# A change to a kernel

A Trainium2 kernel in raw Bass. Each change is traced through the code before it is run; then its result is given, and at the end why.

## The inputs

From the reference program:

~~~python
kernel_name = 'mk_dlrm_tower_d1_rec_r8_0fd68d'
~~~

The reference program's inputs, by name, type and shape:

~~~text
dense_ctx: float32 [512, 16]
ids: int32 [512, 32]
tbl_0: float32 [1000, 64]
tbl_1: float32 [1000, 64]
tbl_2: float32 [1000, 64]
tbl_3: float32 [12500, 64]
tbl_4: float32 [125000, 64]
tbl_5: float32 [12500, 64]
tbl_6: float32 [12500, 64]
tbl_7: float32 [1250, 64]
tbl_8: float32 [12500, 64]
tbl_9: float32 [12500, 64]
tbl_10: float32 [12500, 64]
tbl_11: float32 [12500, 64]
tbl_12: float32 [12500, 64]
tbl_13: float32 [12500, 64]
tbl_14: float32 [125000, 64]
tbl_15: float32 [1000, 64]
tbl_16: float32 [1000, 64]
tbl_17: float32 [12500, 64]
tbl_18: float32 [1250, 64]
tbl_19: float32 [12500, 64]
tbl_20: float32 [1250, 64]
tbl_21: float32 [12500, 64]
tbl_22: float32 [12500, 64]
tbl_23: float32 [1250, 64]
tbl_24: float32 [12500, 64]
tbl_25: float32 [1000, 64]
tbl_26: float32 [1000, 64]
tbl_27: float32 [1000, 64]
tbl_28: float32 [1000, 64]
tbl_29: float32 [1000, 64]
tbl_30: float32 [12500, 64]
tbl_31: float32 [12500, 64]
W_top1: float32 [512, 512]
b_top1: float32 [512]
W_top2: float32 [512, 256]
b_top2: float32 [256]
W_top3: float32 [256, 1]
L0_rec_kernel: float32 [64, 496, 64]
~~~

## The kernel

This version passes the check below.

~~~python
import concourse.bass as bass
from concourse import mybir
from contextlib import ExitStack
F32 = mybir.dt.float32
F32R = mybir.dt.float32r
I32 = mybir.dt.int32
MULT = mybir.AluOpType.mult
ADD = mybir.AluOpType.add
SUB = mybir.AluOpType.subtract
IS_EQUAL = mybir.AluOpType.is_equal
NOT_EQUAL = mybir.AluOpType.not_equal
COPY = mybir.ActivationFunctionType.Copy
RELU = mybir.ActivationFunctionType.Relu
P = 128
FEATURES, EMB, BATCH = 32, 64, 512
BTILES = BATCH // P
COUPLES = FEATURES // 2
TABLE_ROWS = (1000, 1000, 1000, 12500, 125000, 12500, 12500, 1250, 12500, 12500, 12500, 12500, 12500, 12500,
              125000, 1000, 1000, 12500, 1250, 12500, 1250, 12500, 12500, 1250, 12500, 1000, 1000, 1000, 1000,
              1000, 12500, 12500)
DUPLICATED = 12
HOT_COUPLES = (0, 2)
GATHERED = tuple(k for k in range(COUPLES) if k not in HOT_COUPLES)
EARLY_FEATURES = [j for j in range(DUPLICATED) if j // 2 in GATHERED]
ITEMS = [("feature", j) for j in EARLY_FEATURES] + [("couple", k) for k in GATHERED if 2 * k >= DUPLICATED]
HOT = 2 * len(HOT_COUPLES)
HOT_ROWS = 1000
HOT_CHUNKS = 8
HOT_PARTS = HOT_ROWS // HOT_CHUNKS
HOT_FEATURES = [n for n in range(FEATURES) if TABLE_ROWS[n] == HOT_ROWS][:HOT]
COLD_FEATURES = [n for n in range(FEATURES) if n not in HOT_FEATURES]
ORDER = [HOT_FEATURES[2 * HOT_COUPLES.index(k) + h] if k in HOT_COUPLES else
         COLD_FEATURES[2 * GATHERED.index(k) + h] for k in range(COUPLES) for h in range(2)]
TILES = [(j, m) for j in range(1, FEATURES) for m in range((j + 1) // 2)]
NTILES = len(TILES)
ROUND = 4
ROUNDS = NTILES // ROUND
STEPS = NTILES // 2
CHUNK = 16
CHUNKS = NTILES // CHUNK
CHUNK_ROUNDS = CHUNK // ROUND
BLOCK_ROUNDS = P // (2 * ROUND)
BLOCKS = ROUNDS // BLOCK_ROUNDS
STRIP = 32
PAIRS = FEATURES * (FEATURES - 1) // 2
DENSE = 16
H1, H2 = 512, 256
H1T, H2T = H1 // P, H2 // P
AHEAD, EARLY, HOT_AHEAD = 12, 4, 8
HOT_LEAD = 1
TABLE_SLOTS = 4
X_SLOTS = 4
M_SLOTS = 6
HOT_SLOTS = 4
K_SLOTS = 3
PROD_SLOTS = 4
BIL_SLOTS = 3
def first_tile(j):
    return j // 2 * ((j + 1) // 2)
def item_step(n):
    kind, i = ITEMS[n]
    j = i if kind == "feature" else 2 * i
    last = i if kind == "feature" else 2 * i + 1
    slot_free = -(-first_tile(max(0, last - M_SLOTS + 1)) // 2)
    ahead = max(0, first_tile(j) - (EARLY if kind == "feature" else AHEAD)) // 2
    return max(slot_free, ahead, item_step(n - 1) + 1 if n else 0)
def items_of(k):
    return [n for n, (kind, i) in enumerate(ITEMS) if (i // 2 if kind == "feature" else i) == k]
def copies_before(n):
    return sum(kind == "couple" for kind, _ in ITEMS[:n])
def hot_step(k):
    return max(0, first_tile(2 * k) - HOT_AHEAD) // 2
def position(f):
    return 2 * HOT_COUPLES[f // 2] + f % 2
def chunk_round(q):
    return max(0, CHUNK_ROUNDS * q - 5)
def high_round(q):
    return max(q > 1, chunk_round(q) - 3)
def z_row(tile, second):
    r = tile // ROUND
    return r // BLOCK_ROUNDS, STRIP * (tile % ROUND) + 2 * (r % BLOCK_ROUNDS) + second
def build(nc, ids, ids_hot, tables, kpairs, dense_rows, w1, b1, w2, b2, w3, out):
    items_at, hot_at, chunks_at, high_at = {}, {}, {}, {}
    for n in range(len(ITEMS)):
        items_at.setdefault(item_step(n), []).append(n)
    for k in HOT_COUPLES:
        hot_at.setdefault(hot_step(k), []).append(k)
    for q in range(CHUNKS):
        chunks_at.setdefault(chunk_round(q), []).append(q)
        high_at.setdefault(high_round(q), []).append(q)
    uses = []
    for g in range(STEPS):
        uses += [("hot", k) for k in hot_at.get(g, [])] + [("tiles", g)]
    bil_slot = {use: n % BIL_SLOTS for n, use in enumerate(uses)}
    before = {use: uses[n - BIL_SLOTS] for n, use in enumerate(uses) if n >= BIL_SLOTS}
    ctx = ExitStack()
    with ctx:
        def sb(name, shape, dt=F32):
            return ctx.enter_context(nc.sbuf_tensor(name, shape, dt))
        def sem(name):
            return ctx.enter_context(nc.semaphore(name))
        ids_sb = sb("ids_sb", [P, BTILES, FEATURES], I32)
        x_rows = sb("x_rows", [P, X_SLOTS, BTILES, 2 * EMB])
        hot_row = sb("hot_row", [P, HOT_CHUNKS])
        hot_table = sb("hot_table", [P, TABLE_SLOTS, HOT_CHUNKS, 2, EMB], F32R)
        one_hot = sb("one_hot", [P, HOT_SLOTS, BATCH], F32R)
        ident = sb("ident", [P, P])
        x_t = sb("x_t", [P, COUPLES, BATCH])
        x_split = sb("x_split", [P, 2, 2, BATCH], F32R)
        moving = sb("moving", [P, M_SLOTS, 2, BATCH], F32R)
        k_raw = sb("k_raw", [P, 2, CHUNK // 2 * P])
        k_split = sb("k_split", [P, 2, 2, CHUNK // 2 * P], F32R)
        k_st = sb("k_st", [P, K_SLOTS, CHUNK, P], F32R)
        prod = sb("prod", [P, PROD_SLOTS, 2, BATCH])
        pick = sb("pick", [P, 2 * STRIP - 2])
        late = sb("late", [P, 3, BLOCKS, BATCH])
        z_t = late[:, 0, :, :]
        dense_sb = late[:, 1, :, :]
        w1_sb = late[:, 2, :, :]
        b1_sb = sb("b1_sb", [P, H1T])
        w2_sb = sb("w2_sb", [P, H1T, H2])
        b2_sb = sb("b2_sb", [P, H2T])
        w3_sb = sb("w3_sb", [P, H2T])
        y_sb = sb("y_sb", [1, BATCH])
        early = late[:, :, :, :].rearrange("p a b n -> p (a b) n")
        hot_ids = early[:, 0:HOT, :].bitcast(I32)
        hot_raw = early[:, HOT:2 * HOT, :].rearrange("p f (c e) -> p f c e", e=EMB)
        h2_t = prod[:, 0, :, :]
        h1_t = prod[:, 1:3, :, :].rearrange("p a b n -> p (a b) n")
        bil = ctx.enter_context(nc.psum_tensor("bil", [P, BIL_SLOTS, 2, BATCH], F32))
        z_ps = ctx.enter_context(nc.psum_tensor("z_ps", [P, BATCH], F32))
        t_ps = ctx.enter_context(nc.psum_tensor("t_ps", [P, BATCH], F32))
        ids_in = sem("ids_in")
        weights_in = sem("weights_in")
        zeroed = sem("zeroed")
        pick_zeroed = sem("pick_zeroed")
        ident_ready = sem("ident_ready")
        pick_ready = sem("pick_ready")
        gathered = [[sem(f"gathered{i}_{h}") for h in range(2)] for i in range(X_SLOTS)]
        rows_numbered = sem("rows_numbered")
        hot_in = [sem(f"hot_in{f}") for f in range(HOT)]
        hot_high = sem("hot_high")
        hot_low = sem("hot_low")
        hot_made = sem("hot_made")
        hot_used = sem("hot_used")
        hot_added = sem("hot_added")
        hot_ready = sem("hot_ready")
        transposed = sem("transposed")
        x_high = sem("x_high")
        x_low = sem("x_low")
        x_ready = sem("x_ready")
        x_copied = sem("x_copied")
        k_in = [sem(f"k_in{i}") for i in range(2)]
        k_high = sem("k_high")
        k_low = sem("k_low")
        k_placed = [sem(f"k_placed{i}") for i in range(K_SLOTS)]
        bil_done = sem("bil_done")
        prod_done = sem("prod_done")
        summed = sem("summed")
        z_copied = sem("z_copied")
        h1_sum = sem("h1_sum")
        h1_ready = sem("h1_ready")
        h2_sum = sem("h2_sum")
        h2_ready = sem("h2_ready")
        y_sum = sem("y_sum")
        y_ready = sem("y_ready")
        y_out = sem("y_out")
        block = ctx.enter_context(nc.Block())
        @block.gpsimd
        def _(pool):
            pool.wait_ge(zeroed, 1)
            nc.gpsimd.affine_select(out=ident[:, :], in_=ident[:, :], compare_op=NOT_EQUAL, fill=1.0,
                                    base=0, pattern=[[-1, P]], channel_multiplier=1).then_inc(ident_ready, 1)
            nc.gpsimd.iota(hot_row[0:HOT_PARTS, :], pattern=[[1, HOT_CHUNKS]], base=0,
                           channel_multiplier=HOT_CHUNKS,
                           allow_small_or_imprecise_dtypes=True).then_inc(rows_numbered, 1)
            pool.wait_ge(ids_in, 16)
            for n, k in enumerate(GATHERED):
                if n >= X_SLOTS:
                    pool.wait_ge(transposed, items_of(GATHERED[n - X_SLOTS])[-1] + 1)
                for half in range(2):
                    for c in range(BTILES):
                        nc.gpsimd.indirect_dma_start(
                            x_rows[:, n % X_SLOTS, c, half * EMB:(half + 1) * EMB], None, tables[2 * k + half],
                            bass.IndirectOffsetOnAxis(ap=ids_sb[:, c, 2 * k + half:2 * k + half + 1], axis=0),
                        ).then_inc(gathered[n % X_SLOTS][half], 16)
        @block.sync
        def _(sp):
            sp.dma_start(ids_sb[:, :, :], ids).then_inc(ids_in, 16)
            def load_hot(f):
                sp.dma_start(hot_ids[0:HOT_PARTS, f, :],
                             ids_hot[f:f + 1, :].broadcast_to([HOT_PARTS, BATCH])).then_inc(hot_in[f], 16)
                sp.dma_start(hot_raw[0:HOT_PARTS, f, :, :],
                             tables[position(f)].rearrange("(p c) e -> p c e", c=HOT_CHUNKS)).then_inc(hot_in[f], 16)
            for f in range(HOT):
                load_hot(f)
                if f == 1:
                    sp.dma_start(k_raw[:, 0, :], kpairs[0, :, :]).then_inc(k_in[0], 16)
            sp.dma_start(k_raw[:, 1, :], kpairs[1, :, :]).then_inc(k_in[1], 16)
            half = CHUNK // 2
            for q in range(CHUNKS):
                if q == K_SLOTS:
                    sp.wait_ge(hot_low, HOT)
                    sp.wait_ge(hot_made, HOT_CHUNKS * HOT)
                    for dst, src in ((dense_sb, dense_rows), (w1_sb, w1), (b1_sb[:, :], b1),
                                     (w2_sb[:, :, :], w2), (b2_sb[:, :], b2), (w3_sb[:, :], w3)):
                        sp.dma_start(dst, src).then_inc(weights_in, 16)
                sp.wait_ge(k_high, q + 1)
                sp.wait_ge(k_low, q + 1)
                if q + 2 < CHUNKS:
                    sp.dma_start(k_raw[:, q % 2, :], kpairs[q + 2, :, :]).then_inc(k_in[q % 2], 16)
                if q >= K_SLOTS:
                    sp.wait_ge(bil_done, (q - K_SLOTS + 1) * CHUNK // 2)
                for tiles in range(2):
                    for part in range(2):
                        sp.dma_start(
                            k_st[part * EMB:(part + 1) * EMB, q % K_SLOTS, tiles * half:(tiles + 1) * half, :].bitcast(F32),
                            k_split[tiles * EMB:(tiles + 1) * EMB, q % 2, part, :].bitcast(F32).rearrange(
                                "p (t n) -> p t n", t=half),
                        ).then_inc(k_placed[q % K_SLOTS], 16)
            sp.wait_ge(y_ready, 1)
            sp.dma_start(out, y_sb[:, :]).then_inc(y_out, 16)
            sp.wait_ge(y_out, 16)
        @block.scalar
        def _(act):
            def split_k(q):
                act.wait_ge(k_in[q % 2], 16 * (q // 2 + 1))
                if q >= 2:
                    act.wait_ge(k_placed[(q - 2) % K_SLOTS], 64 * ((q - 2) // K_SLOTS + 1))
                nc.scalar.activation(k_split[:, q % 2, 0, :], k_raw[:, q % 2, :], COPY).then_inc(k_high, 1)
            def split_table(f):
                act.wait_ge(hot_in[f], 32)
                if f >= TABLE_SLOTS:
                    act.wait_ge(hot_used, HOT_CHUNKS * (f - TABLE_SLOTS + 1))
                nc.scalar.activation(hot_table[0:HOT_PARTS, f % TABLE_SLOTS, :, 0, :], hot_raw[0:HOT_PARTS, f, :, :],
                                     COPY).then_inc(hot_high, 1)
            def wait_for_slot(j):
                last = j - M_SLOTS
                if last >= 0 and first_tile(last + 1) > 0:
                    act.wait_ge(bil_done, (first_tile(last + 1) - 1) // 2 + 1)
                if last >= 0 and last // 2 in HOT_COUPLES:
                    act.wait_ge(hot_added, 2 * HOT_COUPLES.index(last // 2) + last % 2 + 1)
            def prepare_hot(f):
                j = position(f)
                slot = bil_slot["hot", j // 2]
                act.wait_ge(hot_used, HOT_CHUNKS * (f + 1))
                wait_for_slot(j)
                for part in range(2):
                    for copy in range(2):
                        last = nc.scalar.activation(
                            moving[copy * EMB:(copy + 1) * EMB, j % M_SLOTS, part, :],
                            bil[part * EMB:(part + 1) * EMB, slot, f % 2, :], COPY)
                last.then_inc(hot_ready, 1)
            def prepare_feature(n):
                j = ITEMS[n][1]
                rows = slice(j % 2 * EMB, (j % 2 + 1) * EMB)
                act.wait_ge(transposed, n + 1)
                wait_for_slot(j)
                nc.scalar.activation(moving[:, j % M_SLOTS, 0, :], t_ps[:, :], COPY).then_inc(x_high, 1)
                act.wait_ge(x_low, n + 1)
                nc.scalar.activation(x_t[rows, j // 2, :], t_ps[rows, :], COPY).then_inc(x_ready, 1)
            def prepare_couple(n):
                k = ITEMS[n][1]
                act.wait_ge(transposed, n + 1)
                s = n % 2
                if n >= 2 and ITEMS[n - 2][0] == "couple":
                    act.wait_ge(x_copied, 2 * copies_before(n - 2) + 2)
                nc.scalar.activation(x_split[:, s, 0, :], t_ps[:, :], COPY).then_inc(x_high, 1)
                for feature in range(2):
                    wait_for_slot(2 * k + feature)
                    rows = slice(feature * EMB, (feature + 1) * EMB)
                    for part in range(2):
                        if part == 0:
                            act.wait_ge(x_high, n + 1)
                        else:
                            act.wait_ge(x_low, n + 1)
                        for copy in range(2):
                            last = nc.scalar.activation(
                                moving[copy * EMB:(copy + 1) * EMB, (2 * k + feature) % M_SLOTS, part, :],
                                x_split[rows, s, part, :].bitcast(F32), COPY)
                    last.then_inc(x_copied, 1)
                    if feature == 0:
                        nc.scalar.activation(x_t[:, k, :], t_ps[:, :], COPY).then_inc(x_ready, 1)
            split_table(0)
            split_table(1)
            split_k(0)
            for f in range(2, min(HOT, TABLE_SLOTS)):
                split_table(f)
            for g in range(STEPS):
                if g % 2 == 0:
                    for q in high_at.get(g // 2, []):
                        if q > 0:
                            split_k(q)
                for k in hot_at.get(g, []):
                    for f in range(2 * HOT_COUPLES.index(k), 2 * HOT_COUPLES.index(k) + 2):
                        if f + TABLE_SLOTS - 1 < HOT and f > 0:
                            split_table(f + TABLE_SLOTS - 1)
                        prepare_hot(f)
                for n in items_at.get(g, []):
                    if ITEMS[n][0] == "feature":
                        prepare_feature(n)
                    else:
                        prepare_couple(n)
            act.wait_ge(weights_in, 16 * 6)
            for n in range(H1T):
                act.wait_ge(h1_sum, n + 1)
                nc.scalar.activation(h1_t[:, n, :], bil[:, n // 2, n % 2, :], RELU,
                                     bias=b1_sb[:, n:n + 1]).then_inc(h1_ready, 1)
            for n in range(H2T):
                act.wait_ge(h2_sum, n + 1)
                nc.scalar.activation(h2_t[:, n, :], bil[:, 2, n, :], RELU, bias=b2_sb[:, n:n + 1]).then_inc(h2_ready, 1)
            act.wait_ge(y_sum, 1)
            nc.scalar.activation(y_sb[:, :], t_ps[0:1, :], COPY).then_inc(y_ready, 1)
        @block.vector
        def _(dve):
            nc.vector.memset(ident[:, :], 0.0).then_inc(zeroed, 1)
            nc.vector.memset(pick[:, :], 0.0).then_inc(pick_zeroed, 1)
            dve.wait_ge(pick_zeroed, 1)
            nc.vector.memset(pick[0:EMB, STRIP - 2:STRIP - 1], 1.0)
            nc.vector.memset(pick[EMB:P, STRIP - 1:STRIP], 1.0).then_inc(pick_ready, 1)
            def split_k(q):
                dve.wait_ge(k_high, q + 1)
                nc.vector.tensor_tensor(k_split[:, q % 2, 1, :], k_raw[:, q % 2, :],
                                        k_split[:, q % 2, 0, :].bitcast(F32), SUB).then_inc(k_low, 1)
            def make_hot(f):
                dve.wait_ge(hot_high, f + 1)
                nc.vector.tensor_tensor(hot_table[0:HOT_PARTS, f % TABLE_SLOTS, :, 1, :], hot_raw[0:HOT_PARTS, f, :, :],
                                        hot_table[0:HOT_PARTS, f % TABLE_SLOTS, :, 0, :].bitcast(F32), SUB).then_inc(hot_low, 1)
                if f == 0:
                    dve.wait_ge(rows_numbered, 1)
                for c in range(HOT_CHUNKS):
                    made = f * HOT_CHUNKS + c
                    if made >= HOT_SLOTS:
                        dve.wait_ge(hot_used, made - HOT_SLOTS + 1)
                    nc.vector.tensor_scalar(one_hot[0:HOT_PARTS, made % HOT_SLOTS, :], hot_ids[0:HOT_PARTS, f, :],
                                            hot_row[0:HOT_PARTS, c:c + 1], None, IS_EQUAL).then_inc(hot_made, 1)
            def add_hot(f):
                j = position(f)
                rows = slice(j % 2 * EMB, (j % 2 + 1) * EMB)
                dve.wait_ge(hot_ready, f + 1)
                nc.vector.tensor_tensor(x_t[rows, j // 2, :], moving[EMB:P, j % M_SLOTS, 0, :].bitcast(F32),
                                        moving[EMB:P, j % M_SLOTS, 1, :].bitcast(F32), ADD).then_inc(hot_added, 1)
            def split_x(n):
                kind, i = ITEMS[n]
                dve.wait_ge(x_high, n + 1)
                parts = moving[:, i % M_SLOTS, :, :] if kind == "feature" else x_split[:, n % 2, :, :]
                nc.vector.tensor_tensor(parts[:, 1, :], t_ps[:, :], parts[:, 0, :].bitcast(F32),
                                        SUB).then_inc(x_low, 1)
            starts = {first_tile(2 * m + 2) - 1 for m in range(COUPLES)}
            def multiply(g):
                dve.wait_ge(bil_done, g + 1)
                if g >= PROD_SLOTS:
                    dve.wait_ge(summed, (g - PROD_SLOTS) // 2 + 1)
                for tile in (2 * g, 2 * g + 1):
                    m = TILES[tile][1]
                    if tile in starts:
                        if m in GATHERED:
                            dve.wait_ge(x_ready, items_of(m)[-1] + 1)
                        else:
                            dve.wait_ge(hot_added, 2 * HOT_COUPLES.index(m) + 2)
                slot = bil_slot["tiles", g]
                ma, mb = TILES[2 * g][1], TILES[2 * g + 1][1]
                if mb == ma + 1:
                    nc.vector.tensor_tensor(prod[:, g % PROD_SLOTS, :, :], bil[:, slot, :, :],
                                            x_t[:, ma:ma + 2, :], MULT).then_inc(prod_done, 1)
                else:
                    nc.vector.tensor_tensor(prod[:, g % PROD_SLOTS, 0, :], bil[:, slot, 0, :],
                                            x_t[:, ma, :], MULT)
                    nc.vector.tensor_tensor(prod[:, g % PROD_SLOTS, 1, :], bil[:, slot, 1, :],
                                            x_t[:, mb, :], MULT).then_inc(prod_done, 1)
            def finish_block(g):
                dve.wait_ge(summed, BLOCK_ROUNDS * (g + 1))
                if g == 0:
                    dve.wait_ge(weights_in, 16 * 6)
                nc.vector.tensor_tensor(z_t[:, g, :], z_ps[:, :], dense_sb[:, g, :], ADD).then_inc(z_copied, 1)
            prepared = []
            waiting = []
            for g in range(STEPS):
                if g % 2 == 0:
                    for q in chunks_at.get(g // 2, []):
                        if q > 1:
                            split_k(q)
                for k in [k for step in range(g, g + HOT_LEAD + 1) for k in hot_at.get(step, [])]:
                    for f in (2 * HOT_COUPLES.index(k), 2 * HOT_COUPLES.index(k) + 1):
                        if f in prepared:
                            continue
                        prepared.append(f)
                        make_hot(f)
                        waiting.append(f)
                        if len(waiting) > 1:
                            add_hot(waiting.pop(0))
                        if f < 2:
                            split_k(f)
                while waiting:
                    add_hot(waiting.pop(0))
                for n in items_at.get(g, []):
                    split_x(n)
                if g % (2 * BLOCK_ROUNDS) == 2 and g > 2:
                    finish_block(g // (2 * BLOCK_ROUNDS) - 1)
                multiply(g)
            finish_block(BLOCKS - 1)
        @block.tensor
        def _(pe):
            def wait_for_banks(*use):
                kind, n = before.get(use, (None, None))
                if kind == "tiles":
                    pe.wait_ge(prod_done, n + 1)
                if kind == "hot":
                    pe.wait_ge(hot_ready, 2 * HOT_COUPLES.index(n) + 2)
            def look_up(f):
                pe.wait_ge(hot_low, f + 1)
                slot = bil_slot["hot", HOT_COUPLES[f // 2]]
                if f % 2 == 0:
                    wait_for_banks("hot", HOT_COUPLES[f // 2])
                for c in range(HOT_CHUNKS):
                    made = f * HOT_CHUNKS + c
                    pe.wait_ge(hot_made, made + 1)
                    nc.tensor.matmul(
                        bil[:, slot, f % 2, :], hot_table[0:HOT_PARTS, f % TABLE_SLOTS, c, :, :].rearrange("p a e -> p (a e)"),
                        one_hot[0:HOT_PARTS, made % HOT_SLOTS, :], start=(c == 0), stop=(c == HOT_CHUNKS - 1),
                    ).then_inc(hot_used, 1)
            def transpose(n):
                kind, i = ITEMS[n]
                k = i // 2 if kind == "feature" else i
                slot = GATHERED.index(k) % X_SLOTS
                for half in [i % 2] if kind == "feature" else [0, 1]:
                    pe.wait_ge(gathered[slot][half], 16 * BTILES * (GATHERED.index(k) // X_SLOTS + 1))
                if n >= 1:
                    pe.wait_ge(x_ready, n)
                for c in range(BTILES):
                    if kind == "feature":
                        for copy in range(2):
                            last = nc.tensor.matmul(
                                t_ps[copy * EMB:(copy + 1) * EMB, c * P:(c + 1) * P],
                                x_rows[:, slot, c, i % 2 * EMB:(i % 2 + 1) * EMB], ident[:, :],
                                tile_position=(0, copy * EMB))
                    else:
                        last = nc.tensor.transpose(t_ps[:, c * P:(c + 1) * P], x_rows[:, slot, c, :], ident[:, :])
                last.then_inc(transposed, 1)
            def contract(g):
                slot = bil_slot["tiles", g]
                wait_for_banks("tiles", g)
                for t in range(2):
                    tile = 2 * g + t
                    j = TILES[tile][0]
                    for part in range(2):
                        last = nc.tensor.matmul(
                            bil[:, slot, t, :], k_st[:, tile // CHUNK % K_SLOTS, tile % CHUNK, :],
                            moving[:, j % M_SLOTS, part, :], start=(part == 0), stop=(part == 1))
                last.then_inc(bil_done, 1)
            def sum_round(r):
                g, s = r // BLOCK_ROUNDS, r % BLOCK_ROUNDS
                pe.wait_ge(prod_done, 2 * r + 2)
                if s == 0 and g >= 1:
                    pe.wait_ge(z_copied, g)
                for c in range(ROUND):
                    last = nc.tensor.matmul(
                        z_ps[c * STRIP:(c + 1) * STRIP, :],
                        pick[:, STRIP - 2 - 2 * s:2 * STRIP - 2 - 2 * s],
                        prod[:, (2 * r + c // 2) % PROD_SLOTS, c % 2, :],
                        start=(s == 0), stop=(s == BLOCK_ROUNDS - 1), tile_position=(0, c * STRIP))
                last.then_inc(summed, 1)
            pe.wait_ge(ident_ready, 1)
            pe.wait_ge(pick_ready, 1)
            for g in range(STEPS):
                r = g // 2
                for k in hot_at.get(g, []):
                    look_up(2 * HOT_COUPLES.index(k))
                    look_up(2 * HOT_COUPLES.index(k) + 1)
                for n in items_at.get(g, []):
                    transpose(n)
                if g % (CHUNK // 2) == 0:
                    q = g // (CHUNK // 2)
                    pe.wait_ge(k_placed[q % K_SLOTS], 64 * (q // K_SLOTS + 1))
                for j in sorted({TILES[2 * g][0], TILES[2 * g + 1][0]}):
                    if first_tile(j) >= 2 * g:
                        if j // 2 in HOT_COUPLES:
                            pe.wait_ge(hot_ready, 2 * HOT_COUPLES.index(j // 2) + j % 2 + 1)
                        elif j < DUPLICATED:
                            pe.wait_ge(x_low, ITEMS.index(("feature", j)) + 1)
                        else:
                            pe.wait_ge(x_copied, 2 * copies_before(ITEMS.index(("couple", j // 2))) + j % 2 + 1)
                contract(g)
                if g % 2 == 1 and r >= 1:
                    sum_round(r - 1)
            sum_round(ROUNDS - 1)
            pe.wait_ge(weights_in, 16 * 6)
            pe.wait_ge(z_copied, BLOCKS - 1)
            for n in range(H1T):
                cols = slice(n * P, (n + 1) * P)
                for g in range(BLOCKS - 1):
                    nc.tensor.matmul(bil[:, n // 2, n % 2, :], w1_sb[:, g, cols], z_t[:, g, :],
                                     start=(g == 0), stop=False)
            pe.wait_ge(z_copied, BLOCKS)
            for n in range(H1T):
                nc.tensor.matmul(bil[:, n // 2, n % 2, :], w1_sb[:, BLOCKS - 1, n * P:(n + 1) * P],
                                 z_t[:, BLOCKS - 1, :], start=False, stop=True).then_inc(h1_sum, 1)
            for n in range(H1T):
                pe.wait_ge(h1_ready, n + 1)
                for m in range(H2T):
                    last = nc.tensor.matmul(bil[:, 2, m, :], w2_sb[:, n, m * P:(m + 1) * P], h1_t[:, n, :],
                                            start=(n == 0), stop=(n == H1T - 1))
                    if n == H1T - 1:
                        last.then_inc(h2_sum, 1)
            for m in range(H2T):
                pe.wait_ge(h2_ready, m + 1)
                last = nc.tensor.matmul(t_ps[0:1, :], w3_sb[:, m:m + 1], h2_t[:, m, :],
                                        start=(m == 0), stop=(m == H2T - 1))
            last.then_inc(y_sum, 1)
def kernel(**inputs):
    import numpy as np
    import concourse.bacc as bacc
    from concourse.bass_utils import run_bass_kernel_spmd
    first, second = np.triu_indices(FEATURES, k=1)
    number = {(int(i), int(j)): n for n, (i, j) in enumerate(zip(first, second))}
    def pair(tile, h):
        j, m = TILES[tile]
        if 2 * m + h == j:
            return PAIRS, False
        a, b = ORDER[2 * m + h], ORDER[j]
        return number[min(a, b), max(a, b)], b < a
    weight = np.asarray(inputs["L0_rec_kernel"])
    both = np.concatenate([weight.transpose(1, 0, 2), weight.transpose(1, 2, 0), np.zeros((1, EMB, EMB), weight.dtype)])
    pairs = [pair(t, h) for t in range(NTILES) for h in range(2)]
    padded = both[[2 * PAIRS if n == PAIRS else n + PAIRS * turned for n, turned in pairs]].transpose(1, 0, 2)
    kpairs = padded.reshape(EMB, CHUNKS, 2, CHUNK // 2 * P).transpose(1, 2, 0, 3).reshape(
        CHUNKS, P, CHUNK // 2 * P)
    w1 = np.asarray(inputs["W_top1"])
    row_of = np.full((BLOCKS, P), PAIRS)
    for t in range(NTILES):
        for h in range(2):
            row_of[z_row(t, h)] = pair(t, h)[0]
    dense_of = np.full((BLOCKS, P), DENSE)
    paddings = [z_row(t, 1) for t, (j, m) in enumerate(TILES) if 2 * m + 1 == j]
    for d, at in enumerate(paddings):
        row_of[at], dense_of[at] = PAIRS + d, d
    w1_rows = w1[row_of]
    dense = np.asarray(inputs["dense_ctx"]).T
    dense_rows = np.concatenate([dense, np.zeros((1, BATCH), dense.dtype)], axis=0)[dense_of]
    ids = np.asarray(inputs["ids"])[:, ORDER]
    arrays = {
        "ids": ids.reshape(BTILES, P, FEATURES).transpose(1, 0, 2),
        "ids_hot": ids[:, [position(f) for f in range(HOT)]].T,
        **{f"tbl_{n}": np.asarray(inputs[f"tbl_{n}"]) for n in range(FEATURES)},
        "kpairs": kpairs,
        "dense_rows": dense_rows.transpose(1, 0, 2),
        "w1": w1_rows.transpose(1, 0, 2),
        "b1": np.asarray(inputs["b_top1"]).reshape(H1T, P).T,
        "w2": np.asarray(inputs["W_top2"]).reshape(H1T, P, H2).transpose(1, 0, 2),
        "b2": np.asarray(inputs["b_top2"]).reshape(H2T, P).T,
        "w3": np.asarray(inputs["W_top3"]).reshape(H2T, P).T,
    }
    nc = bacc.Bacc("TRN2", target_bir_lowering=False, num_devices=1)
    aps = {}
    for name in list(arrays):
        array = np.ascontiguousarray(arrays.pop(name))
        arrays[name + "_dram"] = array
        aps[name] = nc.dram_tensor(name + "_dram", array.shape, mybir.dt.from_np(array.dtype),
                                   kind="ExternalInput").ap()
    out = nc.dram_tensor("out_dram", (BATCH, 1), F32, kind="ExternalOutput").ap()
    build(nc, aps["ids"], aps["ids_hot"], [aps[f"tbl_{n}"] for n in ORDER], aps["kpairs"], aps["dense_rows"],
          aps["w1"], aps["b1"], aps["w2"], aps["b2"], aps["w3"], out.rearrange("b o -> o b"))
    result = run_bass_kernel_spmd(nc, [arrays], core_ids=[0])
    return result.results[0]["out_dram"]
~~~

## The check

Each version is built for the chip and then run in the instruction-level simulator with its race detector on. The run must end, and the outputs must be finite and agree with the reference within bounds. A version can fail by a data race, a semaphore race, a deadlock, NaN or inf, wrong values, a read of memory that it has not written, or a refusal by the build. The simulator fills memory that was never written with NaN and refuses most reads of bytes that still belong to an earlier tile. The race detector takes semaphore waits and drains, with what follows from them, as order. Queue order serves between TensorE's matmuls and transposes, except in the row-tile case below; on another engine it does not order a compute instruction's write after an earlier compute instruction's read, whatever the distance. It also counts as data races, when nothing orders them, two engines on one PSUM bank and 32-partition quadrant, reads included; two matmuls from different row tiles of one tiling mode into one bank and quadrant; and two Pool instructions in which different Q7 cores both read or both write the same 16 partitions, the cores being counted from each operand's start partition. A wait on an engine's compute instruction covers its earlier compute instructions. Most reads of SBUF or PSUM bytes last written under another tensor's name are refused, padding included.

## Change 1, to the kernel above

~~~diff
--- before.py
+++ after.py
@@ -18,8 +18,8 @@
 TABLE_ROWS = (1000, 1000, 1000, 12500, 125000, 12500, 12500, 1250, 12500, 12500, 12500, 12500, 12500, 12500,
               125000, 1000, 1000, 12500, 1250, 12500, 1250, 12500, 12500, 1250, 12500, 1000, 1000, 1000, 1000,
               1000, 12500, 12500)
-DUPLICATED = 12
-HOT_COUPLES = (0, 2)
+DUPLICATED = 8
+HOT_COUPLES = (0, 3)
 GATHERED = tuple(k for k in range(COUPLES) if k not in HOT_COUPLES)
 EARLY_FEATURES = [j for j in range(DUPLICATED) if j // 2 in GATHERED]
 ITEMS = [("feature", j) for j in EARLY_FEATURES] + [("couple", k) for k in GATHERED if 2 * k >= DUPLICATED]
@@ -46,7 +46,9 @@
 DENSE = 16
 H1, H2 = 512, 256
 H1T, H2T = H1 // P, H2 // P
-AHEAD, EARLY, HOT_AHEAD = 12, 4, 8
+AHEAD = 12
+EARLY = 7
+HOT_AHEAD = 8
 HOT_LEAD = 1
 TABLE_SLOTS = 4
 X_SLOTS = 4
~~~

### Trace

1. Hunks, in order.
   - `DUPLICATED` goes from 12 to 8 and `HOT_COUPLES` from (0, 2) to (0, 3). This touches `GATHERED`, `ITEMS`, `ORDER`, `position`, `bil_slot`, the `moving` slots `j % M_SLOTS`, the `t_ps` transposes, and the semaphores `transposed`, `x_high`, `x_low`, `x_copied`, `hot_ready`, `hot_added` and `bil_done`.
   - The constant tuple is split into three lines and `EARLY` goes from 4 to 7. It enters `item_step` for "feature" items only. `AHEAD` and `HOT_AHEAD` keep 12 and 8.

2. Derived lists. `GATHERED` is 1, 2, 4, 5, ..., 15, which is 14 couples. `EARLY_FEATURES` is [2, 3, 4, 5]. `ITEMS` is features 2, 3, 4, 5 (n = 0..3), then couples 4..15 (n = 4..15). `ORDER` takes 4 hot features and 28 cold ones, so the host side stays consistent: `ids_hot` uses `position(f)` = 0, 1, 6, 7, and the tables are listed by the same `ORDER`. Each hot table has 1000 rows. No shape changes and no buffer grows.

3. Tile numbers from `first_tile`: j=1:0, 2:1, 3:2, 4:4, 5:6, 6:9, 7:12, 8:16, 9:20, 10:25. Item steps: feature 2 at 0, feature 3 at 1, feature 4 at 2, feature 5 at 3. Couple 4 gives max(2, 2, 4) = 4, couple 5 gives max(5, 6, 5) = 6, and couple 6 gives 12. Is an item ever scheduled after its first tile? Feature 3 is needed by tile 2 (step 1), feature 4 by tile 4 (step 2), feature 5 by tile 6 (step 3), and couple 4 by tile 16 (step 8). Each is in time, because `transpose(n)` comes before `contract(g)` in the same step. `EARLY` = 7 makes the ahead term 0 for all four features, and the increment by one decides instead.

4. Hot steps. `hot_step(0)` = 0. `hot_step(3)` = max(0, 9 - 8) // 2 = 0. Both hot couples are handled at g = 0. `uses` starts ("hot",0), ("hot",3), ("tiles",0), in bil slots 0, 1, 2. None of the three has a predecessor, so no bank wait applies there.

5. Do the `moving` slots of the new hot couple collide? Features 6 and 7 map to slots 0 and 1, the slots of features 0 and 1. Hot features 4 and 5 had slots 4 and 5 with no predecessor. The waits in `wait_for_slot(j)` therefore now apply at step 0.
   - j = 6 (f = 2): last = 0, `first_tile(1)` = 0, so there is no `bil_done` wait. Since 0 // 2 is in `HOT_COUPLES`, ACT waits `hot_added` >= 1.
   - j = 7 (f = 3): last = 1, `first_tile(2)` = 1 > 0, so ACT runs `act.wait_ge(bil_done, (1 - 1) // 2 + 1)`, that is `bil_done` >= 1, and then `hot_added` >= 2.

6. Can `hot_added` reach 1 and 2? The DVE order at g = 0 is make_hot(0), split_k(0), make_hot(1), add_hot(0), split_k(1), make_hot(2), add_hot(1), make_hot(3), add_hot(2), then add_hot(3). `add_hot(0)` needs `hot_ready` >= 1 from `prepare_hot(0)`, which waits only for `hot_used` >= 8. PE's `look_up(0)` supplies that. ACT issues `split_k(1)` before the hot loop, and that needs only a load. `hot_added` 1 and 2 are reachable, so this wait closes.

7. Can `bil_done` reach 1 while ACT stands in `prepare_hot(3)`? Its only increment is `last.then_inc(bil_done, 1)` in `contract`, first at g = 0. That step covers tiles 0 and 1, so j is in {1, 2}. Before it PE runs, for j = 2, with 2 // 2 = 1 not hot and 2 < 8: `pe.wait_ge(x_low, ITEMS.index(("feature", j)) + 1)`, i.e. `x_low` >= 1.
   - `x_low` comes from DVE `split_x(0)`, which follows `dve.wait_ge(x_high, n + 1)`, i.e. `x_high` >= 1.
   - `x_high` comes from ACT `prepare_feature(0)`. In ACT's loop `for k in hot_at.get(g, [])` runs fully before `for n in items_at.get(g, [])`, so `prepare_feature(0)` stands after `prepare_hot(3)` in ACT's own stream.
   - DVE is blocked earlier as well: `split_x(0)` follows add_hot(3), which waits `hot_ready` >= 4, the increment of `prepare_hot(3)` itself.

   The cycle is ACT (`bil_done` >= 1) → PE `contract(0)` (`x_low` >= 1) → DVE `split_x(0)` → ACT. No other instruction increments any of these semaphores, so it holds on every schedule.

8. Does anything fail before the stall? The ACT write of `moving` slot 0 for feature 6 follows `hot_added` >= 1, so DVE's read of feature 0 is over. Feature 0 is never a `j` in `TILES`, so PE does not read it. The write of slot 1 is not reached. PE writes bil slots 0 and 1 once each; ACT reads follow `hot_used` >= 8(f+1). For f = 0, ACT reads bank half 0 while PE writes the other half, which is a different bank (512 fp32 each). Before the stall, hot table use has f < 4 = `TABLE_SLOTS`, and `one_hot` reuse is held by `hot_used`. Nothing here races.

9. Are the remaining places sound? For the Pool gathers at n = 4 (couple 5) the wait is on `items_of(1)[-1] + 1` = 2 transposes. `transpose(0)` is reached, but `transpose(1)` lies beyond `contract(0)`, so Pool stalls as a consequence too. The operands keep their legal forms, and start partitions stay at 0 or 64.

10. Weighing: the certain fault is the three-engine wait cycle at step 0, met before any output is produced. No race or refusal was found ahead of it. The forecast is a deadlock, with ACT held at `bil_done` >= 1 in `prepare_hot(3)`.

Verdict before the run: it deadlocks (chance of passing: 2 in 100).

### Result

The version deadlocked.

~~~text
DeadlockException: Deadlock detected!
simulate(): machine quiescent with 15 timeline(s) still parked — deadlock:
  Core 0: PE waits for DVE, DVE waits for ACT, ACT waits for PE.
  Core 0: PE is stuck at I-1522 (Matmult, kernel.py:449): x_low (Sem127) is 0 and must be >= 1. DVE I-966 (TensorTensor, kernel.py:349) would add 1, but comes 1 instruction after I-964, where DVE is stuck; 15 more instructions would add to it.
  Core 0: DVE is stuck at I-964 (TensorTensor, kernel.py:343): hot_ready (Sem124) is 3 and must be >= 4. ACT I-587 (Activation, kernel.py:252) would add 1, but comes 4 instructions after I-583, where ACT is stuck.
  Core 0: ACT is stuck at I-583 (EventSemaphore, just before kernel.py:252): bil_done (Sem137) is 0 and must be >= 1. PE I-1525 (Matmult, kernel.py:449) would add 1, but comes 3 instructions after I-1522, where PE is stuck; 127 more instructions would add to it.
  Core 0: PL i
~~~

## Trying a fix

Step 7 found this cycle: ACT at `bil_done` 0, needing 1; PE at `x_low` 0, needing 1; DVE at `hot_ready` 3, needing 4. Couple 3 must start after `contract(0)`; the lead must go, or DVE's `add_hot(3)` still precedes `split_x(0)`. The message's end is cut.

~~~diff
--- before.py
+++ after.py
@@ -50,5 +50,5 @@
 EARLY = 7
 HOT_AHEAD = 8
-HOT_LEAD = 1
+HOT_LEAD = 0
 TABLE_SLOTS = 4
 X_SLOTS = 4
@@ -72,5 +72,6 @@
     return sum(kind == "couple" for kind, _ in ITEMS[:n])
 def hot_step(k):
-    return max(0, first_tile(2 * k) - HOT_AHEAD) // 2
+    slot_free = -(-first_tile(max(0, 2 * k + 2 - M_SLOTS)) // 2)
+    return max(slot_free, max(0, first_tile(2 * k) - HOT_AHEAD) // 2)
 def position(f):
     return 2 * HOT_COUPLES[f // 2] + f % 2
~~~

`hot_step(3)` becomes 1 on every engine, after `contract(0)`, and DVE now reaches `split_x(0)` first. The bil slots are reassigned: tiles 1 waits for hot couple 0 and tiles 3 for hot couple 3, both ready by then. Feature 6 is needed only at step 4. No buffer grows. The remaining risk is a fault from the earlier start of the couple items, but their waits follow the derived counts. Chance of passing: 90 in 100.

The patched version passed the check.

The run confirms that the two edits together break the ring and that the check finds no second fault behind it; it does not test either edit alone, and the patched version was not run on a chip. The patch cures the fault. It gives up couple 3's preparation at step 0 and DVE's one-step lead, so `make_hot(2)` and `make_hot(3)` now follow `multiply(0)`.

## Why change 1 failed

The deciding rule is in the code: each engine's program reaches its increment only after its own wait. Before the change couple 2 protected these lines: features 4 and 5 give `last` -2 and -1 in `wait_for_slot`, hence no slot wait. A chip would hang too (not run); the Trainium skill's page on debugging hangs lists unsatisfiable semaphore waits as a cause.

The trace in hindsight. The forecast was right, and step 7 decided it with the true ring of waits.

Step 7 is false where it says "No other instruction increments any of these semaphores": the message counts 15 more instructions that would add to `x_low` and 127 more for `bil_done`. They all come later on the stuck engines, so the cycle stands.

Step 9 is false in "n = 4 (couple 5)": `GATHERED` starts 1, 2, 4, 5, 6, so n = 4 is couple 6. The wait for 2 transposes is right. Step 9 is also false in "start partitions stay at 0 or 64": `sum_round` writes `z_ps` from partition `c * STRIP`, that is 0, 32, 64 and 96. The change does not touch that, and these starts are legal.

The result agrees with step 8 for the simulator: nothing was reported before the stall. The trace named no second fault, and the patched version, which keeps `DUPLICATED = 8`, `HOT_COUPLES = (0, 3)` and `EARLY = 7`, met none.

To carry over. When a change moves which features are prepared early, compute for each one the slot predecessor and the step that frees it, and check that this step's own waits do not need work queued behind the preparation on any engine, one that runs a step ahead included.
